# A change to a kernel

A Trainium2 kernel in Tile for eight cores. Each change is traced through the code before it is run; then its result is given, and at the end why.

## The inputs

From the reference program:

~~~python
kernel_name = 'mk_adj_resnorm_d2_adj_r2_8fed75'
_drawn_inputs = setup_float32
def setup_float32(seed: int=0):
    np.random.seed(seed)
    _w = jnp.asarray
    def _rec_inputs():
        import jax
        import jax.numpy as jnp
        _gk = jax.random.key(0)
        x = -0.0005207 + 1.001 * jax.random.normal(jax.random.fold_in(_gk, 1), (8192, 128), jnp.float32)
        _a = jax.random.bernoulli(jax.random.fold_in(_gk, 2), 0.000976562, (8192, 8192))
        _a = jnp.logical_or(_a, jnp.eye(8192, dtype=bool))
        _af = _a.astype(jnp.float32)
        _af = _af * jax.random.uniform(jax.random.fold_in(_gk, 3), (8192, 8192), jnp.float32, 0.05, 1)
        adj = _af
        return (x, adj)
    x, adj = _rec_inputs()
    def _L0_gnn_setup():
        import jax, jax.numpy as jnp
        import numpy as np
        IN_DIM = 128
        OUT_DIM = 128
        N = 8192
        key = jax.random.key(0)
        k_x, k_adj, k_w, k_b = jax.random.split(key, 4)
        x = jax.random.normal(k_x, (N, IN_DIM), dtype=jnp.float32)
        adj = jax.random.uniform(k_adj, (N, N), dtype=jnp.float32)
        bound = 1.0 / np.sqrt(2 * IN_DIM)
        W = jax.random.uniform(k_w, (OUT_DIM, 2 * IN_DIM), dtype=jnp.float32, minval=-bound, maxval=bound)
        b = jax.random.uniform(k_b, (OUT_DIM,), dtype=jnp.float32, minval=-bound, maxval=bound)
        return {'x': x, 'adj': adj, 'W': W, 'b': b}
    _L0_gnn_all = _L0_gnn_setup()
    _L0_gnn_in = {k: v for k, v in _L0_gnn_all.items() if k in ('W', 'b')}
    del _L0_gnn_all
    def _L1_gnn_setup():
        import jax, jax.numpy as jnp
        import numpy as np
        ALPHA = 0.1
        N, F = (8192, 128)
        key = jax.random.key(0)
        k1, k2, k3 = jax.random.split(key, 3)
        x = jax.random.normal(k1, (N, F), dtype=jnp.float32)
        adj = jax.random.uniform(k2, (N, N), dtype=jnp.float32)
        h = jax.random.normal(k3, (N, F), dtype=jnp.float32)
        return {'x': x, 'adj': adj, 'h': h}
    _L1_gnn_all = _L1_gnn_setup()
    _L1_gnn_in = {k: v for k, v in _L1_gnn_all.items() if k in ('h',)}
    del _L1_gnn_all
    return {'x': x, 'adj': adj, 'L0_gnn_W': _L0_gnn_in['W'], 'L0_gnn_b': _L0_gnn_in['b'], 'L1_gnn_h': _L1_gnn_in['h']}
def setup_float32(seed=0):
    import zlib
    import numpy as np
    out = dict(_drawn_inputs(seed))
    spreads = {}
    factors = {}
    for name, (base, spread) in spreads.items():
        noise = np.random.default_rng([zlib.crc32(name.encode()), seed]).standard_normal(out[name].shape)
        drawn = base * np.exp(spread * noise) if base else spread * noise
        out[name] = jnp.asarray(drawn.astype(out[name].dtype))
    for name, factor in factors.items():
        out[name] = (out[name] * factor).astype(out[name].dtype)
    return out
def setup_inputs():
    return {k: jnp.asarray(v).astype(jnp.bfloat16) for k, v in setup_float32(0).items()}
~~~

## The kernel

This version passes the check below.

~~~python
from collections import deque
from contextlib import ExitStack
from concourse import bass, mybir
from concourse.masks import make_identity
FP = mybir.dt.float32
BF = mybir.dt.bfloat16
ALU = mybir.AluOpType
ACT = mybir.ActivationFunctionType
ENG = mybir.EngineType
GROUPS = [list(range(8))]
EPS = 1e-5
NQ = 8
FG = ((0, 1), (2, 3), (4, 5), (6,), (7,))
BANK = ((0, 0), (0, 1), (1, 0), (1, 1), (2, 0), (2, 1), (1, 2), (3, 0))
FGOF = {q: g for g, qs in enumerate(FG) for q in qs}
HN = 4
PREFETCH = 3
MM = 0.066
X1_WAIT, X1_LAST = 6.5, 5.0
def pace():
    t, ts = 4.0, []
    for n in range(4 * NQ):
        ts.append(t)
        t += 3.2 if n < 3 else 1.6
        if n > 8 and n % 4 == 0:
            t += 0.75
    return ts
def input_shard_spec():
    return {
        "adj": (("core_a", "core_b"), None),
        "L1_gnn_h": (("core_a", "core_b"), None),
    }
def kernel(tc, ins, outs):
    nc = tc.nc
    x, adj, W, b, h = (ins[k] for k in ("x", "adj", "L0_gnn_W", "L0_gnn_b", "L1_gnn_h"))
    out = outs[0]
    pid = nc.sync.partition_id()
    blk = pid // 2
    half = pid % 2
    apid = nc.scalar.partition_id()
    with (
        tc.sbuf_pool(name="const", bufs=1) as cpool,
        tc.sbuf_pool(name="wk", bufs=2) as wk,
        tc.psum_pool(name="pacc", bufs=1) as pacc,
        tc.manual_schedule(engines={ENG.PE, ENG.DVE, ENG.Activation, ENG.SP, ENG.Pool}),
    ):
        idb = cpool.tile([128, 128], BF, name="idb")
        make_identity(nc, idb[:])
        ones = cpool.tile([1, 128], BF, name="ones")
        nc.gpsimd.memset(ones[:], 1.0)
        epst = cpool.tile([128, 1], FP, name="epst")
        nc.gpsimd.memset(epst[:], EPS)
        warm = cpool.tile([128, 1], FP, name="warm")
        nc.scalar.activation(warm[:], epst[:], ACT.Sqrt, bias=epst[:])
        wsb = cpool.tile([128, 256], BF, name="wsb")
        bsb = cpool.tile([1, 128], BF, name="bsb")
        xown = cpool.tile([128, 8, 128], BF, name="xown")
        hsb = cpool.tile([128, 8, 128], BF, name="hsb")
        wT = cpool.tile([128, 2, 128], BF, name="wT")
        xT = cpool.tile([128, 8, 128], BF, name="xT")
        adjT = [cpool.tile([128, 32, 128], FP, name=f"adjT{q}") for q in range(NQ)]
        x1all = [cpool.tile([128, 8, 128], BF, name=f"x1all{q}") for q in range(NQ)]
        x1t = cpool.tile([128, 8, 128], FP, name="x1t")
        adjv = adj[:, :].rearrange("(p b k) (a g m) -> b k a g p m", p=128, b=2, a=4, g=4)
        xv = x[:, :].rearrange("(a p k) d -> a p k d", a=4, k=16)
        hv = h[:, :].rearrange("(p b k) d -> b p k d", b=2, k=8)
        def ln_stats(y, n):
            st = wk.tile([128, n, 6], FP, name=f"st{n}")
            mv = wk.tile([128, n, 2], FP, name=f"mv{n}")
            rs = wk.tile([128, n, 1], FP, name=f"rs{n}")
            for k in range(n):
                nc.vector.bn_stats(st[:, k, :], y[:, k, :])
            for k in range(n):
                nc.vector.bn_aggr(mv[:, k, :], st[:, k, :])
            nc.scalar.activation(rs[:], mv[:, :, 1:2], ACT.Sqrt, bias=epst[:])
            return mv, rs
        def ln_norm(y, mv, rs, dst, n):
            nc.vector.reciprocal(rs[:], rs[:])
            for k in range(n):
                nc.vector.tensor_scalar(dst[:, k, :], y[:, k, :], mv[:, k, 0:1], rs[:, k, 0:1],
                                        ALU.subtract, ALU.mult)
        acc = [pacc.tile([128, 4, 128], FP, name=f"acc{i}") for i in range(4)]
        def blockT(q, a, kk):
            return adjT[q][:, a * 8 + kk // 2, :].bitcast(BF).rearrange("p (i e) -> p e i", e=2)[:, kk % 2, :]
        scr = acc[3][:, 3, :]
        todo = sorted(((rc, kc, a) for rc in range(NQ) for kc in range(NQ) for a in range(4)),
                      key=lambda u: (FGOF[u[0]], u[1], u[0], u[2]))
        started, laid, avail = set(), set(), {}
        clk = {"pe": 0.0}
        def l1_mm(rc, kc, a):
            bank, i = BANK[rc]
            for r in (2 * a, 2 * a + 1):
                nc.tensor.matmul(acc[bank][:, i, :], lhsT=blockT(rc, a, 8 * (r % 2) + kc),
                                 rhs=x1all[kc][:, r, :], start=bank not in started,
                                 stop=(kc == NQ - 1 and r == 7), skip_group_check=True)
                started.add(bank)
            clk["pe"] += 2 * MM
        def l1_until(t, most=1000):
            while clk["pe"] < t and most:
                most -= 1
                u = next((u for u in todo if (u[0], u[2]) in laid and clk["pe"] >= avail.get(u[1], 1e9)), None)
                if u is None:
                    nxt = min((v for v in avail.values() if v > clk["pe"]), default=t)
                    clk["pe"] = min(t, nxt)
                else:
                    todo.remove(u)
                    l1_mm(*u)
        st8 = {}
        def send(cc, i, dst, mine):
            inc = cc.remote_dma_broadcast_einops(dst, mine, remote_sem=cc.sems[i], repeat="R p f -> S p R f")
            cc.wait_inc(cc.sems[i], inc, acquire=[dst])
        def epi_a(q):
            y = wk.tile([128, 1, 128], FP, name="y1")
            nc.vector.scalar_tensor_tensor(y[:, 0, :], st8["wp"][:], 0.0, xown[:, q, :], ALU.max, ALU.add)
            st8["ln"] = (y, *ln_stats(y, 1))
        def epi_b(q):
            x1 = wk.tile([128, 1, 128], BF, name="x1")
            ln_norm(*st8["ln"], x1, 1)
            send(st8["cc"], q, x1all[q][:], x1[:, 0, :])
            if q < HN:
                nc.gpsimd.tensor_copy(x1t[:, q, :], x1[:, 0, :])
            else:
                nc.gpsimd.tensor_add(x1t[:, q, :], x1t[:, q, :], x1[:, 0, :])
        with (
            tc.sbuf_pool(name="xp", bufs=1) as xpool,
            tc.sbuf_pool(name="nat", bufs=4) as npool,
            tc.collective(replica_groups=GROUPS, shared_outs=[t[:] for t in x1all], sems=NQ) as cc,
        ):
            st8["cc"] = cc
            nats = deque()
            def load_x(a):
                nc.sync.dma_start(out=xall[:, a].rearrange("p k d -> p (k d)"),
                                  in_=xv[a].rearrange("p k d -> p (k d)"))
            def load(n):
                if n >= 4 * NQ:
                    return
                q, a = n // 4, n % 4
                if 0 < n < 4:
                    load_x(n)
                nt = npool.tile([128, 4, 512], BF, name="nat")
                nc.sync.dma_start(
                    out=nt[:],
                    in_=adjv[bass.ds(half, 1), q, a].rearrange("b g (c v) m -> (b g) c v m", v=4))
                nats.append(nt)
                if n == 0:
                    load_x(0)
                if n == 2:
                    nc.sync.dma_start(out=wsb[:], in_=W[:, :])
                    nc.sync.dma_start(out=bsb[:], in_=b[:].unsqueeze(0))
                if n == 16:
                    nc.sync.dma_start(out=hsb[:].rearrange("p k d -> p (k d)"),
                                      in_=hv[bass.ds(half, 1)].rearrange("b p k d -> p (b k d)"))
            xall = xpool.tile([128, 4, 16, 128], BF, name="xall")
            for n in range(PREFETCH):
                load(n)
            ts = pace()
            def dummy(k):
                for _ in range(k):
                    nc.tensor.matmul(scr, lhsT=idb[:], rhs=idb[:], start=True, stop=True)
            later = {}
            for n in range(4 * NQ):
                q, a = n // 4, n % 4
                if a == 0:
                    hps = pacc.tile([128, 128], FP, name="hps", tag="hps", bufs=2)
                load(n + PREFETCH)
                nt = nats.popleft()
                nc.vector.transpose(
                    adjT[q][:, a * 8:a * 8 + 8, :].rearrange("p s (t v) -> p v s t", v=4),
                    nt[:].bitcast(FP).rearrange("p v (t s) -> p v s t", s=8))
                l1_until(ts[n])
                if n == 3:
                    nc.scalar.copy(xown[:].rearrange("p k d -> p (k d)"),
                                   xall[:].rearrange("p a k d -> p (a k d)")[:, bass.ds(apid * 1024, 1024)])
                    for gg in range(2):
                        px = pacc.tile([128, 4, 128], BF, name="px", tag="misc", bufs=2)
                        for k in range(4):
                            nc.tensor.transpose(px[:, k, :], xown[:, gg * 4 + k, :], idb[:])
                        nc.scalar.copy(xT[:, gg * 4:(gg + 1) * 4, :], px[:])
                if n == 2:
                    pw = pacc.tile([128, 4, 128], BF, name="pw", tag="misc", bufs=2)
                    for k in range(2):
                        nc.tensor.transpose(pw[:, k, :], wsb[:, k * 128:(k + 1) * 128], idb[:])
                    nc.scalar.copy(wT[:], pw[:, 0:2, :])
                if n < 6:
                    dummy(8 if n else 24)
                for kk in range(16):
                    nc.tensor.matmul(hps[:], lhsT=xall[:, a, kk, :], rhs=blockT(q, a, kk),
                                     start=(a == 0 and kk == 0), stop=(a == 3 and kk == 15))
                clk["pe"] = max(clk["pe"], ts[n]) + 16 * MM
                laid.add((q, a))
                if n == 18:
                    h01 = xpool.tile([128, 8, 128], FP, name="h01")
                    nc.gpsimd.tensor_scalar(h01[:], hsb[:], 0.1, None, ALU.mult)
                    nc.gpsimd.tensor_add(x1t[:, 0:HN, :], x1t[:, 0:HN, :], h01[:, 0:HN, :])
                    nc.gpsimd.tensor_copy(x1t[:, HN:, :], h01[:, HN:, :])
                for act in later.pop(n, ()):
                    act()
                if a == 3:
                    hT = wk.tile([128, 128], BF, name="hT")
                    nc.scalar.copy(hT[:], hps[:])
                    wp = pacc.tile([128, 128], FP, name="wp", tag="misc", bufs=2)
                    nc.tensor.matmul(wp[:], lhsT=xT[:, q, :], rhs=wT[:, 0, :], start=True, stop=False)
                    nc.tensor.matmul(wp[:], lhsT=ones[:], rhs=bsb[:], start=False, stop=False)
                    l1_until(clk["pe"] + 0.3)
                    nc.tensor.matmul(wp[:], lhsT=hT[:], rhs=wT[:, 1, :], start=False, stop=True)
                    clk["pe"] += 0.4
                    st8["wp"] = wp
                    avail[q] = clk["pe"] + (X1_WAIT if q < NQ - 1 else X1_LAST)
                    later[n + 1] = [lambda q=q: epi_a(q)]
                    later[n + 2] = [lambda q=q: epi_b(q)]
            for n in sorted(later):
                for act in later[n]:
                    act()
            l1_until(avail[NQ - 1])
        with ExitStack() as ostack, tc.sbuf_pool(name="og", bufs=1) as opool:
            ov = out[:, :].rearrange("(a p b k) d -> b p a (k d)", a=4, b=2, k=8)
            ogs = [opool.tile([128, 8, len(qs), 128], BF, name=f"og{g}") for g, qs in enumerate(FG)]
            cc = ostack.enter_context(tc.collective(replica_groups=GROUPS, shared_outs=[t[:] for t in ogs], sems=len(FG)))
            for g, qs in enumerate(FG):
                n, k0 = len(qs), qs[0]
                for u in [u for u in todo if u[0] in qs]:
                    l1_mm(*u)
                y = wk.tile([128, n, 128], FP, name=f"y{n}")
                nc.vector.scalar_tensor_tensor(y[:], acc[BANK[k0][0]][:, BANK[k0][1]:BANK[k0][1] + n, :], 0.9, x1t[:, k0:k0 + n, :],
                                               ALU.mult, ALU.add)
                mv, rs = ln_stats(y, n)
                o = wk.tile([128, n, 128], BF, name=f"o{n}")
                ln_norm(y, mv, rs, o, n)
                og = ogs[g]
                send(cc, g, og[:].rearrange("p r k d -> p r (k d)"), o[:].rearrange("p k d -> p (k d)"))
                for bb in range(2):
                    nc.sync.dma_start(out=ov[bb, :, :, k0 * 128:(k0 + n) * 128],
                                      in_=og[:].rearrange("p (a b) k d -> b p a (k d)", b=2)[bb])
~~~

## The check

Each version is built for the chip and then run in the instruction-level simulator with its race detector on. The run must end, and the outputs must be finite and agree with the reference within bounds. A version can fail by a data race, a semaphore race, a deadlock, NaN or inf, wrong values, a read of memory that it has not written, or a refusal by the build. The simulator fills memory that was never written with NaN and refuses most reads of bytes that still belong to an earlier tile. Tile gives a tile its slot at its first write; tiles of one tag take their slots in the order in which the code first writes them, while other ready work may be reordered; a deadlock over slots is found when the kernel is built.

## Change 1, to the kernel above

~~~diff
--- before.py
+++ after.py
@@ -16,7 +16,7 @@
 HN = 4
 PREFETCH = 3
 MM = 0.066
-X1_WAIT, X1_LAST = 6.5, 5.0
+X1_WAIT, X1_LAST = 5.8, 3.8
 def pace():
     t, ts = 4.0, []
     for n in range(4 * NQ):
@@ -50,6 +50,8 @@
         nc.gpsimd.memset(ones[:], 1.0)
         epst = cpool.tile([128, 1], FP, name="epst")
         nc.gpsimd.memset(epst[:], EPS)
+        onef = cpool.tile([128, 2], FP, name="onef")
+        nc.gpsimd.memset(onef[:], 1.0)
         warm = cpool.tile([128, 1], FP, name="warm")
         nc.scalar.activation(warm[:], epst[:], ACT.Sqrt, bias=epst[:])
         wsb = cpool.tile([128, 256], BF, name="wsb")
@@ -67,22 +69,26 @@
         def ln_stats(y, n):
             st = wk.tile([128, n, 6], FP, name=f"st{n}")
             mv = wk.tile([128, n, 2], FP, name=f"mv{n}")
-            rs = wk.tile([128, n, 1], FP, name=f"rs{n}")
+            sd = wk.tile([128, n, 1], FP, name=f"sd{n}")
             for k in range(n):
                 nc.vector.bn_stats(st[:, k, :], y[:, k, :])
             for k in range(n):
                 nc.vector.bn_aggr(mv[:, k, :], st[:, k, :])
-            nc.scalar.activation(rs[:], mv[:, :, 1:2], ACT.Sqrt, bias=epst[:])
-            return mv, rs
-        def ln_norm(y, mv, rs, dst, n):
-            nc.vector.reciprocal(rs[:], rs[:])
+            nc.scalar.activation(sd[:], mv[:, :, 1:2], ACT.Sqrt, bias=epst[:])
+            return mv, sd
+        def ln_norm(y, mv, sd, dst, n, pool=False):
+            eng = nc.gpsimd if pool else nc.vector
+            if pool:
+                nc.gpsimd.tensor_tensor(sd[:], onef[:, 0:n].unsqueeze(2), sd[:], ALU.divide)
+            else:
+                nc.vector.reciprocal(sd[:], sd[:])
             for k in range(n):
-                nc.vector.tensor_scalar(dst[:, k, :], y[:, k, :], mv[:, k, 0:1], rs[:, k, 0:1],
-                                        ALU.subtract, ALU.mult)
+                eng.tensor_scalar(dst[:, k, :], y[:, k, :], mv[:, k, 0:1], sd[:, k, :], ALU.subtract, ALU.mult)
         acc = [pacc.tile([128, 4, 128], FP, name=f"acc{i}") for i in range(4)]
         def blockT(q, a, kk):
             return adjT[q][:, a * 8 + kk // 2, :].bitcast(BF).rearrange("p (i e) -> p e i", e=2)[:, kk % 2, :]
         scr = acc[3][:, 3, :]
+        wps = [pacc.tile([128, 4, 128], FP, name=f"wp{i}") for i in range(2)]
         todo = sorted(((rc, kc, a) for rc in range(NQ) for kc in range(NQ) for a in range(4)),
                       key=lambda u: (FGOF[u[0]], u[1], u[0], u[2]))
         started, laid, avail = set(), set(), {}
@@ -111,11 +117,11 @@
             cc.wait_inc(cc.sems[i], inc, acquire=[dst])
         def epi_a(q):
             y = wk.tile([128, 1, 128], FP, name="y1")
-            nc.vector.scalar_tensor_tensor(y[:, 0, :], st8["wp"][:], 0.0, xown[:, q, :], ALU.max, ALU.add)
+            nc.vector.scalar_tensor_tensor(y[:, 0, :], wps[q // 4][:, q % 4, :], 0.0, xown[:, q, :], ALU.max, ALU.add)
             st8["ln"] = (y, *ln_stats(y, 1))
         def epi_b(q):
             x1 = wk.tile([128, 1, 128], BF, name="x1")
-            ln_norm(*st8["ln"], x1, 1)
+            ln_norm(*st8["ln"], x1, 1, pool=True)
             send(st8["cc"], q, x1all[q][:], x1[:, 0, :])
             if q < HN:
                 nc.gpsimd.tensor_copy(x1t[:, q, :], x1[:, 0, :])
@@ -135,15 +141,13 @@
                 if n >= 4 * NQ:
                     return
                 q, a = n // 4, n % 4
-                if 0 < n < 4:
+                if n < 4:
                     load_x(n)
                 nt = npool.tile([128, 4, 512], BF, name="nat")
                 nc.sync.dma_start(
                     out=nt[:],
                     in_=adjv[bass.ds(half, 1), q, a].rearrange("b g (c v) m -> (b g) c v m", v=4))
                 nats.append(nt)
-                if n == 0:
-                    load_x(0)
                 if n == 2:
                     nc.sync.dma_start(out=wsb[:], in_=W[:, :])
                     nc.sync.dma_start(out=bsb[:], in_=b[:].unsqueeze(0))
@@ -172,17 +176,17 @@
                     nc.scalar.copy(xown[:].rearrange("p k d -> p (k d)"),
                                    xall[:].rearrange("p a k d -> p (a k d)")[:, bass.ds(apid * 1024, 1024)])
                     for gg in range(2):
-                        px = pacc.tile([128, 4, 128], BF, name="px", tag="misc", bufs=2)
+                        px = acc[gg][:].rearrange("p k d -> p (k d)").bitcast(BF).rearrange("p (k d) -> p k d", k=8)
                         for k in range(4):
                             nc.tensor.transpose(px[:, k, :], xown[:, gg * 4 + k, :], idb[:])
-                        nc.scalar.copy(xT[:, gg * 4:(gg + 1) * 4, :], px[:])
+                        nc.scalar.copy(xT[:, gg * 4:(gg + 1) * 4, :], px[:, 0:4, :])
                 if n == 2:
-                    pw = pacc.tile([128, 4, 128], BF, name="pw", tag="misc", bufs=2)
+                    pw = acc[2][:].rearrange("p k d -> p (k d)").bitcast(BF).rearrange("p (k d) -> p k d", k=8)
                     for k in range(2):
                         nc.tensor.transpose(pw[:, k, :], wsb[:, k * 128:(k + 1) * 128], idb[:])
                     nc.scalar.copy(wT[:], pw[:, 0:2, :])
-                if n < 6:
-                    dummy(8 if n else 24)
+                if n < 5:
+                    dummy(14 if n else 60)
                 for kk in range(16):
                     nc.tensor.matmul(hps[:], lhsT=xall[:, a, kk, :], rhs=blockT(q, a, kk),
                                      start=(a == 0 and kk == 0), stop=(a == 3 and kk == 15))
@@ -195,16 +199,22 @@
                     nc.gpsimd.tensor_copy(x1t[:, HN:, :], h01[:, HN:, :])
                 for act in later.pop(n, ()):
                     act()
+                if n in (3, 4):
+                    i = n - 3
+                    for k in range(4):
+                        o = wps[i][:, k, :]
+                        nc.tensor.matmul(o, lhsT=ones[:], rhs=bsb[:], start=k == 0, stop=False, skip_group_check=True)
+                    for k in range(4):
+                        o = wps[i][:, k, :]
+                        nc.tensor.matmul(o, lhsT=xT[:, 4 * i + k, :], rhs=wT[:, 0, :], start=False, stop=False,
+                                         skip_group_check=True)
                 if a == 3:
                     hT = wk.tile([128, 128], BF, name="hT")
                     nc.scalar.copy(hT[:], hps[:])
-                    wp = pacc.tile([128, 128], FP, name="wp", tag="misc", bufs=2)
-                    nc.tensor.matmul(wp[:], lhsT=xT[:, q, :], rhs=wT[:, 0, :], start=True, stop=False)
-                    nc.tensor.matmul(wp[:], lhsT=ones[:], rhs=bsb[:], start=False, stop=False)
                     l1_until(clk["pe"] + 0.3)
-                    nc.tensor.matmul(wp[:], lhsT=hT[:], rhs=wT[:, 1, :], start=False, stop=True)
-                    clk["pe"] += 0.4
-                    st8["wp"] = wp
+                    nc.tensor.matmul(wps[q // 4][:, q % 4, :], lhsT=hT[:], rhs=wT[:, 1, :],
+                                     start=False, stop=True, skip_group_check=True)
+                    clk["pe"] += 0.1
                     avail[q] = clk["pe"] + (X1_WAIT if q < NQ - 1 else X1_LAST)
                     later[n + 1] = [lambda q=q: epi_a(q)]
                     later[n + 2] = [lambda q=q: epi_b(q)]
~~~

### Trace

1. Hunks in order:
- `X1_WAIT, X1_LAST` go from 6.5, 5.0 to 5.8, 3.8. This touches only the build-time model clock that places `l1_mm`.
- New `onef`, [128, 2] fp32, memset to 1.0 on Pool.
- `ln_stats` and `ln_norm`: `rs` is renamed `sd`. A `pool=True` branch puts a divide and `tensor_scalar` on Pool.
- New `wps`: two PSUM tiles of [128, 4, 128] fp32, one bank each.
- `epi_a` reads `wps[q // 4][:, q % 4, :]`; `epi_b` passes `pool=True`.
- `load_x(0)` moves ahead of the first `nat` load.
- `px` and `pw` become bf16 views of `acc[0]`, `acc[1]` and `acc[2]`. The tag `misc` disappears.
- Dummy counts are now 60 and 14, for n < 5.
- At n = 3 and 4, bias and x·W products for four chunks go into `wps[i]`. The a == 3 step adds only the hT product.

2. PSUM space. `acc` takes 4 banks, `hps` with bufs=2 takes 2, `wps` takes 2: 8 of 8. The old `misc` used 2 banks (pw, px and wp all shared it), and none of its users remains. Exactly full, and it fits.

3. View shapes. `acc[gg][:]` flattens to 512 fp32, bitcasts to 1024 bf16, and splits as k=8, d=128. Slices k = 0..3 are [128, 128] bf16, starting at bytes 0, 256, 512 and 768. The Trainium skill (PSUM page) says a 2-byte transpose writes aligned word pairs, and elements land correctly for unit step, even length and a 4-byte start. All four starts and the length 128 satisfy that. `px[:, 0:4, :]` reads exactly what was written, and `pw[:, 0:2, :]` likewise.

4. Do these transposes destroy a partial sum in `acc`? They run at n = 2 and 3. An `l1_mm` needs `clk["pe"] >= avail.get(u[1], 1e9)`, and `avail[0]` is first set at the end of iteration 3. `started` is therefore empty when they run. Each bank's first later matmul has `start=bank not in started` true, so it clears the bits and overwrites. The ACT reads of `acc[0..2]` precede those PE writes in tracing order, and same-bank accesses by two engines are serialized by the tracker.

5. Dummies write `scr = acc[3][:, 3, :]` with start=True for n = 0..4. `acc[3]` accumulates only rc = 7, whose `laid` entries start at n = 28. No sum is open there.

6. Accumulation in `wps`. At n = 3, i = 0: the bias matmul for k = 0 has start=True and clears the bank's bits. k = 1, 2, 3 use start=False on disjoint columns with clear bits, so they overwrite. The four x·W matmuls then find set bits and add. The a == 3 step at n = 3 comes later in the iteration and adds the hT product to column block 0. At n = 7, 11, 15 blocks 1, 2, 3 receive theirs; no start=True touches the bank again. For i = 1 at n = 4 the same happens, with hT products at n = 19, 23, 27, 31. Each sum is bias + x·W + h·W, as before in another order. This is the "first_mm only on the first matmul in the bank" idiom.

7. Operands at n = 3: is `xT[:, 0:4]` ready? The two `nc.scalar.copy` calls into `xT` are earlier in the same iteration and cover both halves, so `xT[:, 4:8]` exists for n = 4. `wT` is written at n = 2, and `bsb` is loaded in `load(2)` during prefetch. All writers come first under those names.

8. Can DVE read `wps[0]` while PE writes it? `epi_a(0)` is traced at n = 4, where PE writes `wps[1]`. PE returns to `wps[0]` at n = 7. Even if it got there early, the bank overlap tracker orders the pair. Reading block 0 with blocks 1..3 unfinished is permitted on hardware, and those matmuls carry `skip_group_check=True`.

9. Can the shorter wait place an L1 matmul before `epi_b` has filled `x1all[kc]`? First trip: ts[3] = 4 + 3·3.2 = 13.6. After the kk loop clk = 14.656, then 14.956, then 15.056, so avail[0] = 20.856. `epi_b(0)` is traced in iteration 5, where `l1_until(ts[5])` stops at 16.8. The matmul for kc = 0 first qualifies in iteration 7: 20.0 + 1.056 = 21.056.

10. A middle trip, q = 3, n = 15: avail ≈ ts[15] + 1.456 + 5.8 = ts[15] + 7.256, plus at most one 0.132 overshoot. `epi_b(3)` is in iteration 17, where ts[17] = ts[15] + 1.6 + 2.35 = ts[15] + 3.95. The margin is over 3. Does clk drift past ts? An a == 3 iteration uses about 1.456 plus overshoot 0.132, which is under 1.6, so no. Last trip: q = 7 puts its epilogues at keys 32 and 33, which the loop over `sorted(later)` emits before `l1_until(avail[NQ - 1])`. 3.8 is harmless, and leftovers are drained by `for u in [u for u in todo if u[0] in qs]`.

11. Pool operands. `onef[:, 0:1].unsqueeze(2)` is [128, 1, 1], equal to `sd` for n = 1. `y`, `mv`, `sd` and `x1` are all SBUF, so the ban on PSUM for Pool is not touched. 1/sd is the same value as the reciprocal; sd ≥ sqrt(1e-5), so no inf. `sd[:, k, :]` is [128, 1], a proper scalar. The Trainium skill does not say whether Pool takes divide, a residual doubt.

12. Pool-to-Pool chain: divide, then `tensor_scalar`, then `tensor_copy` or `tensor_add` into `x1t`. The GPSIMD page warns that Q7 cores are not ordered across instructions when partitions cross cores; here every operand stays on its partition, and dependencies are tracked anyway. `send` reads `x1` after the Pool write by the same tracking.

13. `x1t` order: copies for q = 0..3 are traced at n = 5, 9, 13, 17. The h01 add and the upper copy are at n = 18, and adds for q ≥ 4 start at n = 21. Unchanged.

14. Slots: `st8["ln"]` holds one set; `epi_b(q)` precedes `epi_a(q+1)` (n = 5, then 8), within bufs=2. Pool waits on DVE stats and ACT sqrt traced an iteration earlier, and neither waits on later Pool work. No cycle appears.

15. `load_x(0)` earlier: `xall` is allocated before the prefetch loop, and all four parts are loaded by iteration 0 (`load(3)`), before n = 3 reads them.

16. Weighing: no fault was found. The riskiest new access is the shared `wps` bank, closed by `start=k == 0` as the only start in the bank. Next is the reuse of `acc[0..2]`, closed by `start=bank not in started`. The remaining doubt is whether the builder accepts divide on Pool. A pass is expected.

Verdict before the run: it passes the check (chance of passing: 86 in 100).

### Result

The version was refused by the build.

~~~text
AssertionError: tensor_tensor on nc.gpsimd: divide with in0 dt.float32, in1 dt.float32 and out dt.float32 has no Pool-engine datapath: with a floating-point out the Pool engine runs only pow, or add, subtract and mult on floating-point inputs (neuron-cc: NCC_IBIR766 "the Pool engine only supports pow/add/subtract/mult for float TensorTensor", or NCC_IXCG966 / NCC_IXCG083 when in0 is a 32- or 64-bit integer); use nc.vector.tensor_tensor
~~~

## Trying a fix

Step 11 left the fault as a residual doubt: `epi_b` passes `pool=True`, so `nc.gpsimd.tensor_tensor` divides fp32 `onef` by fp32 `sd` into fp32. The message allows Pool only pow, add, subtract and mult there. The repair needs 1/sd from that list; pow with exponent -1 keeps it on Pool.

~~~diff
--- before.py
+++ after.py
@@ -52,5 +52,5 @@
         nc.gpsimd.memset(epst[:], EPS)
         onef = cpool.tile([128, 2], FP, name="onef")
-        nc.gpsimd.memset(onef[:], 1.0)
+        nc.gpsimd.memset(onef[:], -1.0)
         warm = cpool.tile([128, 1], FP, name="warm")
         nc.scalar.activation(warm[:], epst[:], ACT.Sqrt, bias=epst[:])
@@ -80,5 +80,5 @@
             eng = nc.gpsimd if pool else nc.vector
             if pool:
-                nc.gpsimd.tensor_tensor(sd[:], onef[:, 0:n].unsqueeze(2), sd[:], ALU.divide)
+                nc.gpsimd.tensor_tensor(sd[:], sd[:], onef[:, 0:n].unsqueeze(2), ALU.pow)
             else:
                 nc.vector.reciprocal(sd[:], sd[:])
~~~

The message names pow as an operation that Pool runs with a floating-point output. With `sd` as base and -1.0 as exponent the result is 1/sd, and `sd` stays positive because of `EPS`. `onef` has no other reader, so its new value harms nothing. Space and order of access stay the same. The remaining risks are the operand order of pow and a second refusal, perhaps of the Pool `tensor_scalar`, that the first one hid. A pass is likely. Chance of passing: 84 in 100.

The patched version passed the check.

The run confirms that Pool accepts pow with three fp32 operands, and also the Pool `tensor_scalar` with `ALU.subtract` and `ALU.mult`; the patched version was not run on a chip. The patch cures the fault and gives up nothing of the change: the normalization in `epi_b` stays on Pool. Its two lines were tested together. No other printed line asks for a divide.

## Why change 1 failed

The deciding rule comes from the build: an operation is legal for one engine with given dtypes, and being legal in shape, memory and value does not make it so. Before the change the inverse came from `nc.vector.reciprocal(rs[:], rs[:])` in every call of `ln_norm`, so no Pool divide was asked for. The branch that the final groups take still uses the Vector reciprocal.

On a chip. The build refuses this version, so no program exists and nothing reaches a chip.

The trace in hindsight. Step 11 went wrong. It checked shapes, memory space and values for the divide, left its legality on Pool as a residual doubt, and step 16 still forecast a pass. The code showed two ALU operations new to `nc.gpsimd`: `ALU.subtract` in the `tensor_scalar`, which the patched version keeps and the check accepts, and `ALU.divide`. Before the change the printed Pool arithmetic was mult and add. With nothing printed that showed a Pool divide to be legal, that line was the riskiest, yet step 16 ranked the `wps` bank and the reuse of `acc[0..2]` above it.

Step 10 also counts one overshoot where two are possible, and its answer that clk does not drift past ts is false. An a == 3 iteration adds 1.056, then 0.3 with up to 0.132 of overshoot, then 0.1, which makes up to 1.588. With up to 0.132 from the first `l1_until` it ends about 1.72 after ts[n], above 1.6. The slip of about 0.12 is far below the margin of over 3. Step 9, with the first `l1_mm` for kc = 0 in iteration 7, is unaffected.

To carry over. When a change moves arithmetic to `nc.gpsimd`, check each ALU operation with its dtypes against what Pool supports: by the message, a Pool `tensor_tensor` with floating-point output takes only pow, or add, subtract and mult on floating-point inputs. An operation that is new to that engine and that nothing printed shows to be legal there should lower the forecast.
